# A change to a kernel

A Trainium2 kernel in Tile. Each change is traced through the code before it is run; then its result is given, and at the end why.

## The inputs

From the reference program:

~~~python
kernel_name = 'mk_xattn_seq_d4_seqx_r4_e0be34'
~~~

The reference program's inputs, by name, type and shape:

~~~text
x: float32 [16, 100, 256]
ctx_1024: float32 [16, 361, 256]
L0_xattn_sa_q_W: float32 [256, 256]
L0_xattn_sa_q_b: float32 [256]
L0_xattn_sa_k_W: float32 [256, 256]
L0_xattn_sa_k_b: float32 [256]
L0_xattn_sa_v_W: float32 [256, 256]
L0_xattn_sa_v_b: float32 [256]
L0_xattn_ca_q_W: float32 [256, 256]
L0_xattn_ca_q_b: float32 [256]
L0_xattn_ca_k_W: float32 [256, 256]
L0_xattn_ca_k_b: float32 [256]
L0_xattn_ca_v_W: float32 [256, 256]
L0_xattn_ca_v_b: float32 [256]
L0_xattn_m_Wq: float32 [16, 16, 256]
L0_xattn_m_bq: float32 [16, 16]
L0_xattn_m_Wk: float32 [16, 16, 256]
L0_xattn_m_bk: float32 [16, 16]
L0_xattn_m_Wv: float32 [16, 16, 256]
L0_xattn_m_bv: float32 [16, 16]
L0_xattn_m_Wo: float32 [256, 256]
L0_xattn_m_bo: float32 [256]
L0_xattn_c_Wq: float32 [16, 16, 256]
L0_xattn_c_bq: float32 [16, 16]
L0_xattn_c_Wk: float32 [16, 16, 256]
L0_xattn_c_bk: float32 [16, 16]
L0_xattn_c_Wv: float32 [16, 16, 256]
L0_xattn_c_bv: float32 [16, 16]
L0_xattn_c_Wo: float32 [256, 256]
L0_xattn_c_bo: float32 [256]
L0_xattn_ff_W1: float32 [1024, 256]
L0_xattn_ff_b1: float32 [1024]
L0_xattn_ff_W2: float32 [256, 1024]
L0_xattn_ff_b2: float32 [256]
L0_xattn_ln1_g: float32 [256]
L0_xattn_ln1_b: float32 [256]
L0_xattn_ln2_g: float32 [256]
L0_xattn_ln2_b: float32 [256]
L0_xattn_ln3_g: float32 [256]
L0_xattn_ln3_b: float32 [256]
L1_xattn_sa_wq: float32 [256, 256]
L1_xattn_sa_wk: float32 [256, 256]
L1_xattn_sa_wv: float32 [256, 256]
L1_xattn_sa_wo: float32 [256, 256]
L1_xattn_samlp_wg: float32 [256, 1024]
L1_xattn_samlp_wu: float32 [256, 1024]
L1_xattn_samlp_wd: float32 [1024, 256]
L1_xattn_ca_wq: float32 [256, 256]
L1_xattn_ca_wk: float32 [256, 256]
L1_xattn_ca_wv: float32 [256, 256]
L1_xattn_ca_wo: float32 [256, 256]
L1_xattn_camlp_wg: float32 [256, 1024]
L1_xattn_camlp_wu: float32 [256, 1024]
L1_xattn_camlp_wd: float32 [1024, 256]
L2_xattn_norm1_scale: float32 [256]
L2_xattn_norm2_scale: float32 [256]
L2_xattn_Wq: float32 [256, 256]
L2_xattn_bq: float32 [256]
L2_xattn_Wk: float32 [256, 256]
L2_xattn_bk: float32 [256]
L2_xattn_Wv: float32 [256, 256]
L2_xattn_bv: float32 [256]
L2_xattn_Wz: float32 [256, 256]
L2_xattn_bz: float32 [256]
L2_xattn_Wgz: float32 [256, 256]
L2_xattn_bgz: float32 [256]
L2_xattn_Wgh: float32 [256, 256]
L2_xattn_bgh: float32 [256]
L2_xattn_Wg1: float32 [256, 64]
L2_xattn_bg1: float32 [64]
L2_xattn_Wg2: float32 [64, 256]
L2_xattn_bg2: float32 [256]
L2_xattn_Wgc1: float32 [256, 64]
L2_xattn_bgc1: float32 [64]
L2_xattn_Wgc2: float32 [64, 256]
L2_xattn_bgc2: float32 [256]
L2_xattn_Awq: float32 [256, 256]
L2_xattn_abq: float32 [256]
L2_xattn_Awk: float32 [256, 256]
L2_xattn_abk: float32 [256]
L2_xattn_Awv: float32 [256, 256]
L2_xattn_abv: float32 [256]
L2_xattn_Awo: float32 [256, 256]
L2_xattn_abo: float32 [256]
L2_xattn_Wf1: float32 [256, 1024]
L2_xattn_bf1: float32 [1024]
L2_xattn_Wf2: float32 [1024, 256]
L2_xattn_bf2: float32 [256]
L3_xattn_trans_W: float32 [512, 256]
L3_xattn_trans_b: float32 [256]
~~~

## The kernel

This version passes the check below. Parts that the changes do not touch are left out, as marked.

~~~python
import math
from contextlib import ExitStack, contextmanager
import concourse.bass as bass
import concourse.tile as tile
from concourse import mybir
from concourse.masks import make_identity
from concourse._compat import with_exitstack
F32 = mybir.dt.float32
F32R = mybir.dt.float32r
BF16 = mybir.dt.bfloat16
AF = mybir.ActivationFunctionType
ALU = mybir.AluOpType
AX = mybir.AxisListType
PSUM = bass.MemoryType.PSUM
DRAM = bass.MemoryType.DRAM
P = 128
NB, S, T, D = 16, 100, 361, 256
TC, NTC = 121, 3
TP = TC * NTC
TE = T + 1
TX = 364
FF = 1024
NG, GB = 4, 4
GT = GB * S
NEG = -1.0e30
VECS = [
# ... lines 27 to 34 left out
VCOL, NVEC = {}, 0
# ... lines 36 to 39 left out
def tile_chain(ctx: ExitStack, tc: tile.TileContext, a: dict, out: bass.AP):
    nc = tc.nc
    E = mybir.EngineType
    ctx.enter_context(tc.manual_schedule(engines={E.PE, E.DVE, E.Activation, E.Pool}))
    const = ctx.enter_context(tc.tile_pool(name="const", bufs=1))
    small = ctx.enter_context(tc.tile_pool(name="small", bufs=4))
    dram = ctx.enter_context(tc.tile_pool(name="dram", bufs=2, space=DRAM))
    stage = ctx.enter_context(tc.tile_pool(name="stage", bufs=3))
    pairs = ctx.enter_context(tc.tile_pool(name="pairs", bufs=4))
    tmp = ctx.enter_context(tc.tile_pool(name="tmp", bufs=3))
    att = ctx.enter_context(tc.tile_pool(name="att", bufs=2))
    with tc.tile_pool(name="warm", bufs=1, space=PSUM) as wps, tc.tile_pool(name="warm_s", bufs=1) as wsb:
        one = wsb.tile([P, 512], BF16, name="one")
        nc.vector.memset(one, 1.0)
        junk = wps.tile([P, 512], F32, name="junk")
        for _ in range(8):
            nc.tensor.matmul(junk, lhsT=one[:, :P], rhs=one, start=True, stop=True)
    vec = const.tile([P, NVEC], F32, name="vec")
    nc.sync.dma_start(vec, a["vecs"])
    def vcol(name, c, rows=P):
        k = VCOL[name] + c
        return vec[:rows, k : k + 1]
    def vspan(name, n, rows=P):
        k = VCOL[name]
        return vec[:rows, k : k + n]
    xT = a["xT"].rearrange("(c p) t -> p c t", p=P)
    xs = []
    for g in range(NG):
        xs.append(const.tile([P, 2, GT], F32, name=f"x{g}"))
    def load_x(g):
        nc.sync.dma_start(xs[g], xT[:, :, g * GT : (g + 1) * GT])
    ident = const.tile([P, P], F32, name="ident")
    make_identity(nc, ident)
    identb = const.tile([S, S], BF16, name="identb")
    nc.gpsimd.tensor_copy(identb, ident[:S, :S])
    ones = const.tile([P, P], F32, name="ones")
    nc.gpsimd.memset(ones, 1.0 / D)
    eps5 = const.tile([P, 1], F32, name="eps5")
    nc.gpsimd.memset(eps5, 1e-5)
    eps6 = const.tile([P, 1], F32, name="eps6")
    nc.gpsimd.memset(eps6, 1e-6)
    zero = tmp.tile([S, 4, S], F32, tag="t3", name="zero")
    nc.gpsimd.memset(zero, 0.0)
    nc.gpsimd.affine_select(
        out=zero, in_=zero, compare_op=ALU.is_ge, fill=NEG, base=0, pattern=[[0, 4], [-1, S]], channel_multiplier=1
    )
    sel4 = tmp.tile([P, 4], F32, tag="t1", name="sel4")
    nc.gpsimd.memset(sel4, 1.0)
    nc.gpsimd.affine_select(
        out=sel4, in_=sel4, compare_op=ALU.is_ge, fill=0.0, base=0, pattern=[[-32, 4]], channel_multiplier=1
    )
    nc.gpsimd.affine_select(
        out=sel4, in_=sel4, compare_op=ALU.is_ge, fill=0.0, base=15, pattern=[[32, 4]], channel_multiplier=-1
    )
    parity = const.tile([P, 2], F32, name="parity")
    nc.vector.tensor_reduce(parity[:, 0:1], sel4, AX.X, ALU.add)
    nc.vector.tensor_scalar(parity[:, 1:2], parity[:, 0:1], -1.0, 1.0, ALU.mult, ALU.add)
    cnt = const.tile([S, 112], F32, name="cnt")
    nc.gpsimd.memset(cnt, 1.0)
    nc.gpsimd.memset(cnt[:, 16:32], 0.0)
    cnt16 = [cnt[:, 0:32], cnt[:, 16:48]]
    cnt64 = cnt[:, 48:112]
    pexp = [const.tile([S, 4 * S], F32, name=f"P{i}") for i in range(6)]
    vals = []
    for i in range(2):
        t = const.tile([TC, NTC, 512], F32, name=f"va{i}")
        nc.gpsimd.memset(t, 0.0)
        vals.append(t)
    vals4 = [t[:, :, i * D : (i + 1) * D] for t in vals for i in range(2)]
    turns = {}
    def turn(key, of):
        turns[key] = turns.get(key, -1) + 1
        return of[turns[key] % len(of)]
    def wide(v):
        return bass.AP(tensor=v.tensor, offset=v.offset, ap=[list(v.ap[0]), [64, 8], [48, 2], [1, 16]])
    made = [0]
    class Flow:
        def __init__(self):
            self.q, self.side, self.got = [], [], {}
            self.ups = 0
        def put(self, key, gen):
            (self.side if key[0] in ("w", "r") else self.q).append((key, gen))
        def tailed(self):
            return bool(self.q) and self.q[0][0][0] == "t"
        def front(self, key, gen):
            self.q.insert(1 if self.tailed() else 0, (key, gen))
        def step(self, item):
            key, gen = item
            try:
                return next(gen)
            except StopIteration as r:
                (self.side if item in self.side else self.q).remove(item)
                self.got[key] = r.value
                return "end"
        def free(self, k):
            group = self.q[k][0][1]
            return self.q[k][0][0] == "kv" or all(o[0] == "kv" or o[1] != group for o, _ in self.q[:k])
        def fill(self, n=1):
            for _ in range(n):
                for item in list(self.side):
                    self.step(item)
                k = 0
                while k < len(self.q):
                    if not self.free(k):
                        k += 1
                        continue
# ... lines 146 to 151 left out
        def find(self, key):
            return next(i for i in self.side + self.q if i[0] == key)
        def need(self, key):
            while key not in self.got:
                item = self.find(key)
                if item in self.q and not self.free(self.q.index(item)):
                    item = next(i for i in self.q if i[0][0] != "kv" and i[0][1] == key[1])
                self.step(item)
            return self.got.pop(key)
        def upto(self, key, some, n):
            while len(some) < n:
                self.step(self.find(key))
        def among(self, key):
            while self.tailed():
                self.fill()
                if key not in self.got:
                    self.step(self.find(key))
        def finish(self, key):
            while any(o == key for o, _ in self.q):
                self.step(self.find(key))
        def end(self, kind):
            while any(o[0] == kind for o, _ in self.q):
                self.step(next(i for i in self.q if i[0][0] == kind))
        def drain(self):
            while self.q or self.side:
                self.fill()
    flow = Flow()
    class Coming:
        def __init__(self, key, some=None, at=0):
            self.key, self.some, self.at = key, [] if some is None else some, at
        def __getitem__(self, i):
            flow.upto(self.key, self.some, self.at + i + 1)
            return self.some[self.at + i]
        def __len__(self):
            return len(self.some)
        def append(self, t):
            self.some.append(t)
        def behind(self, at):
            return Coming(self.key, self.some, at)
    SETS = {
# ... lines 192 to 197 left out
    NOSYNC = mybir.DependencyInfo(mybir.DependencyClass.NoSync, mybir.DependencyReason.DATA)
    table = {"set": None, "load": None, "used": []}
    def look_up(out_, in_, func, among=("ln", "gelu", "gelut", "silu"), **kw):
        if table["set"] not in (among if func == AF.Exp else SETS) or func not in SETS[table["set"]][1]:
            table["set"] = next(n for n in among if func in SETS[n][1])
            load = nc.scalar.preload_act_table_set(SETS[table["set"]][0]).ins
            for i in table["used"][-16:]:
                tc.add_manual_dep(load, i.name, NOSYNC, reason="table")
            table["load"], table["used"] = load, []
        with tc.issue_after(table["load"]):
            table["used"].append(nc.scalar.activation(out_, in_, func, **kw).ins)
    NPT = 6
    def clear_pads():
        for t in pexp:
            nc.gpsimd.memset(t[:, T:TP], 0.0)
    REST = "rest"
    def mm(dst, ps):
        made[0] += 1
        n = len(ps)
        for i, (l, r) in enumerate(ps):
            nc.tensor.matmul(dst, lhsT=l, rhs=r, start=i == 0, stop=i == n - 1)
    def mm3(dst, ps, first=True, last=True):
        made[0] += 1
        ms = []
        for (lh, ll), (rh, rl) in ps:
            ms += [(lh, rh), (lh, rl), (ll, rh)]
        n = len(ms)
        for i, (l, r) in enumerate(ms):
            nc.tensor.matmul(dst, lhsT=l, rhs=r, start=first and i == 0, stop=last and i == n - 1)
    def part(t, *i):
        return t[:, 0][(slice(None),) + i], t[:, 1][(slice(None),) + i]
    def split(hi, lo, src, fast=False):
        nc.vector.tensor_copy(hi, src)
        if fast:
            nc.vector.tensor_tensor(lo, src, hi, ALU.subtract)
        else:
            nc.gpsimd.tensor_tensor(lo, src, hi, ALU.subtract)
    def split_ps(hi, lo, src, bias=None, scale=None):
        if bias is not None:
            nc.scalar.activation(hi, src, AF.Identity, bias=bias)
            nc.vector.scalar_tensor_tensor(lo, src, bias, hi, ALU.add, ALU.subtract)
        else:
            s = 1.0 if scale is None else scale
            nc.scalar.activation(hi, src, AF.Copy, scale=s)
            nc.vector.scalar_tensor_tensor(lo, src, s, hi, ALU.mult, ALU.subtract)
    def split_by(hi, lo, src, bias=None, scale=None):
        f = tmp.tile([P, GT], F32, tag="t1", name="f1")[:, : src.shape[-1]]
        if bias is not None:
            nc.scalar.activation(f, src, AF.Identity, bias=bias)
        else:
            nc.scalar.activation(f, src, AF.Copy, scale=1.0 if scale is None else scale)
        nc.gpsimd.tensor_copy(hi, f)
        nc.gpsimd.tensor_tensor(lo, f, hi, ALU.subtract)
    def pair(tag="xp", pool=None, name="xp"):
        return (pool or pairs).tile([P, 2, 2, GT], F32R, tag=tag, name=name)
    def split_x(x, light=False):
        t = pair()
        for c in range(2):
            if light:
                nc.gpsimd.tensor_copy(t[:, 0, c, :], x[:, c, :])
                nc.gpsimd.tensor_tensor(t[:, 1, c, :], x[:, c, :], t[:, 0, c, :], ALU.subtract)
            else:
                split(t[:, 0, c, :], t[:, 1, c, :], x[:, c, :], True)
        return t
    def gcols(t):
        return lambda k: part(t, k, slice(None))
    flip = [0]
    def unit_tile(wp):
        return wp.tile([P, 2, 2, D], F32R, tag="w", name="w")
    def stage_tile(n):
        return stage.tile([P, 2, TX], F32, tag="raw", name="raw")[:, :, :n]
    def load_raw(view):
        raw = stage_tile(D)
        nc.sync.dma_start(raw, view.rearrange("(c p) n -> p c n", p=P))
        return raw
    def unit(t, raw, scale):
        nc.gpsimd.tensor_scalar(raw, raw, scale, None, ALU.mult)
        nc.gpsimd.tensor_copy(t[:, 0], raw)
        nc.gpsimd.tensor_tensor(t[:, 1], raw, t[:, 0], ALU.subtract)
    def bring(jobs, to, every, when=None, high=None):
        while when is not None and not when():
            yield REST
        ahead = []
        for job in jobs + [None]:
            if job is not None:
                ahead.append((job, load_raw(job[1])))
            if len(ahead) == 2 or job is None:
                (wp, _, scale), raw = ahead.pop(0)
                while wp == []:
                    yield REST
                t = unit_tile(wp[0] if isinstance(wp, list) else wp)
                if scale is not None:
                    nc.gpsimd.tensor_scalar(raw, raw, scale, None, ALU.mult)
                if high == "ACT":
                    nc.scalar.copy(t[:, 0], raw)
                else:
                    (nc.vector if high == "DVE" else nc.gpsimd).tensor_copy(t[:, 0], raw)
                nc.gpsimd.tensor_tensor(t[:, 1], raw, t[:, 0], ALU.subtract)
                to.append(t)
            for _ in range(every):
                yield REST
    def up_jobs(wp, name):
        return [(wp, a[name][:, j * D : (j + 1) * D], None) for j in range(FF // D)]
    def down_jobs(wp, name):
        return [(wp, a[name][j * D : (j + 1) * D, :], None) for j in range(FF // D)]
    def wcols(w, k, c):
        return part(w, k, slice(c * P, (c + 1) * P))
    def fuse(ps, t, left, right, n=D, at=0, scale=None):
        for ci in range(2):
            b = ps.tile([P, 512], F32, tag="mm", name="fuse_ps")
            mm(b[:, :n], [(left[:, k, ci * P : (ci + 1) * P], right[:, k, :n]) for k in range(2)])
            split_ps(t[:, 0, ci, at : at + n], t[:, 1, ci, at : at + n], b[:, :n], scale=scale)
    def fuse_bias(ps, dst, w, v, add, chunks, rows=P, at=0):
        b = ps.tile([P, 512], F32, tag="mm", name="fuseb_ps")
        for c in range(chunks):
            mm(b[at : at + rows, c : c + 1], [(w[:, k, c * P : c * P + rows], v(k)) for k in range(2)])
        nc.vector.tensor_tensor(dst[at : at + rows, :chunks], b[at : at + rows, :chunks], add, ALU.add)
    def linear(ps, w, x, to, tag="mm"):
        for c in range(2):
            b = ps.tile([P, 512], F32, tag=tag, name="lin_ps")
            mm3(b[:, :GT], [(wcols(w, k, c), x(k)) for k in range(2)])
            to(c, b[:, :GT])
            yield
    def out_residual(ps, w, o, x, bias):
        def to(c, b):
            if bias is None:
                nc.vector.tensor_tensor(x[:, c, :], b, x[:, c, :], ALU.add)
            else:
                nc.vector.scalar_tensor_tensor(x[:, c, :], b, bias(c), x[:, c, :], ALU.add, ALU.add)
        yield from linear(ps, w, gcols(o), to)
    def urgent(gen):
        while True:
            with tc.high_priority():
                try:
                    next(gen)
                except StopIteration as r:
                    return r.value
            yield
    def run(gen):
        for _ in gen:
            pass
    def rstd_of(ps, src, eps, light=False):
        sq = tmp.tile([P, 2, GT], F32, tag="t3", name="sq")
        if light:
            nc.gpsimd.tensor_tensor(sq, src, src, ALU.mult)
        else:
            nc.scalar.activation(sq, src, AF.Square)
        (nc.gpsimd if light else nc.vector).tensor_tensor(sq[:, 0, :], sq[:, 0, :], sq[:, 1, :], ALU.add)
        yield REST
        yield REST
        v = ps.tile([P, 512], F32, tag="mm", name="var_ps")
        mm(v[:, :GT], [(ones, sq[:, 0, :])])
        r = tmp.tile([P, GT], F32, tag="t1", name="rstd")
        look_up(r, v[:, :GT], AF.Ln, bias=eps)
        look_up(r, r, AF.Exp, scale=-0.5)
        yield
        return r, sq
    def layernorm(ps, x, gname, bname, light=False):
        xa = tmp.tile([P, GT], F32, tag="t1", name="xa")
        (nc.gpsimd if light else nc.vector).tensor_tensor(xa, x[:, 0, :], x[:, 1, :], ALU.add)
        yield REST
        yield REST
        m = ps.tile([P, 512], F32, tag="mm", name="mean_ps")
        mm(m[:, :GT], [(ones, xa)])
        xc = tmp.tile([P, 2, GT], F32, tag="t3", name="xc")
        for c in range(2):
            nc.vector.tensor_tensor(xc[:, c, :], x[:, c, :], m[:, :GT], ALU.subtract)
        yield
        rstd, _ = yield from rstd_of(ps, xc, eps5, light)
        for c in range(2):
            nc.vector.scalar_tensor_tensor(xc[:, c, :], xc[:, c, :], vcol(gname, c), rstd, ALU.mult, ALU.mult)
            nc.gpsimd.tensor_scalar(x[:, c, :], xc[:, c, :], vcol(bname, c), None, ALU.add)
            yield
    def rmsnorm(ps, x, sname, pool=None, place=None):
        rstd, n = yield from rstd_of(ps, x, eps6)
        while place is not None and not place():
            yield REST
        t = pair("lq", pool) if pool else pair()
        for c in range(2):
            nc.vector.scalar_tensor_tensor(n[:, c, :], x[:, c, :], vcol(sname, c), rstd, ALU.mult, ALU.mult)
            split(t[:, 0, c, :], t[:, 1, c, :], n[:, c, :], fast=c == 0)
        yield
        return t
    def to_dram(src, n, tag):
        dr = dram.tile([2, D, n], F32, tag=tag, name=tag)
        nc.sync.dma_start(
            dr.rearrange("l (c p) t -> p (l c) t", p=P), src[:, :, :, :n].rearrange("p a b t -> p (a b) t").bitcast(F32)
        )
        return dr
    def project(ps, w, x, bias=None, pool=None, by=split_by):
        t = pair(pool[1], pool[0], "lq") if pool else pair("kc", att, "kc")
        yield from linear(
            ps, w, x, lambda c, b: by(t[:, 0, c, :], t[:, 1, c, :], b, None if bias is None else bias(c))
        )
        return t
    twos = []
    def project_two(ps, w, x, bias, light=False):
        t = twos[0].tile([P, 2, 2, 2, GT], F32R, tag="two", name="two")
        def to(c, b):
            f = tmp.tile([P, GT], F32, tag="t1", name="f2")
            nc.scalar.activation(f, b, AF.Identity, bias=bias(c))
            for i in range(2):
                nc.vector.tensor_scalar(t[:, 0, c, i, :], f, parity[:, i : i + 1], None, ALU.mult)
            if not light:
                for i in range(2):
                    nc.vector.scalar_tensor_tensor(
                        t[:, 1, c, i, :], f, parity[:, i : i + 1], t[:, 0, c, i, :], ALU.mult, ALU.subtract
                    )
                return
            for i in range(2):
                nc.gpsimd.tensor_tensor(f, f, t[:, 0, c, i, :], ALU.subtract)
            for i in range(2):
                nc.gpsimd.tensor_scalar(t[:, 1, c, i, :], f, parity[:, i : i + 1], None, ALU.mult)
        yield from linear(ps, w, x, to)
        return t
    def recips(ps, sums, nh, rests):
        e = D // nh
        for _ in range(rests):
            yield REST
        rs = small.tile([S, nh, 1], F32, tag="rs", name="rs")
        nc.vector.reciprocal(rs[:, :, 0], sums[:, :nh])
        yield REST
        rx = att.tile([S, nh, e], F32, tag="rx", name="rx")
        nc.scalar.copy(rx, rs.to_broadcast([S, nh, e]))
        rf = rx.rearrange("p h e -> p (h e)")
        yield REST
        yield REST
        tp = ps.tile([P, 512], F32, tag="mm", name="rT_ps")
        made[0] += 1
        for c in range(2):
            nc.tensor.transpose(tp[:, c * S : (c + 1) * S], rf[:, c * P : (c + 1) * P], ident[:S, :S])
        rT = att.tile([P, 2 * S], F32, tag="rT", name="rT")
        nc.scalar.copy(rT, tp[:, : 2 * S])
        return rT
    def split_o(of, oP, bl):
        sl = slice(bl * S, (bl + 1) * S)
        nc.gpsimd.tensor_copy(oP[:, 0, :, sl], of)
        nc.gpsimd.tensor_tensor(oP[:, 1, :, sl], of, oP[:, 0, :, sl], ALU.subtract)
    def head_units(nh):
        if nh == 16:
            return [[8 * c + i + 2 * j for j in range(4)] for c in range(2) for i in range(2)]
        return [list(range(4 * u, 4 * u + 4)) for u in range(nh // 4)]
    def place(h, nh):
        if nh == 16:
            c, i, j = h // 8, h % 2, (h % 8) // 2
            return c, slice(32 * j, 32 * j + 32), slice(32 * h, 32 * h + 32), i == 0, i == 1
        e = D // nh
        c, j = h * e // P, (h * e) % P
        return c, slice(j, j + e), slice(h * e, (h + 1) * e), True, True
    def values(o, hs, nh, va, rows, pT, n, alone=False):
        if nh == 4 and len(hs) == 4:
            for u in range(2):
# ... lines 450 to 459 left out
    def evac(dst, src, act):
        if act:
            nc.scalar.copy(dst, src)
        else:
            nc.vector.tensor_copy(dst, src)
    def cross_phase(ps, nh, pro, load_kv, score, epi, plan, after=None, started=False, beat=None, late=None, **sets):
# ... lines 466 to 468 left out
        N = len(seq)
        kv, q, of, pts, pTs, total, scs, nms = {}, {}, {}, {}, {}, {}, {}, {}
        done, ended = [-1], []
        def kv_of(b):
            flow.front(
                ("kv", b), load_kv(b, lambda: nh != 16 or done[0] >= b - 2 and all(o[0] != "t" for o, _ in flow.q))
            )
        if not started:
            flow.put(("q", 0), pro(0))
            kv_of(0)
        def scores(n):
            b, u = seq[n]
            g, bl = b // GB, b % GB
            if u == 0:
                if bl == 0:
                    q[g] = flow.need(("q", g))
                    q[g, "o"] = pair(name="oP")
                    if g + 1 < NG:
                        flow.put(("q", g + 1), pro(g + 1))
                    elif after is not None:
                        after()
                kv[b] = flow.need(("kv", b))
                if b + 1 < NB:
                    kv_of(b + 1)
                total[b] = small.tile([S, 16], F32, tag="sums", name="sums")
            scs[n] = [ps.tile([P, 512], F32, tag="sc", name="sc") for _ in range(4)]
            score(q[g], bl, kv[b][0], units[u], scs[n])
        def high(n, i):
            nms[n, i] = nm = small.tile([S, 1], F32, tag="nm1", name="nm1", bufs=6)
            nc.vector.tensor_reduce(nm, scs[n][i][:S, :T], AX.X, ALU.max, negate=True)
        def soft(n, i):
            b, u = seq[n]
            h = units[u][i]
            pts[n, i] = pt = turn("P", pexp)
            look_up(
                pt[:, :T], scs[n][i][:S, :T], AF.Exp, **sets, bias=nms.pop((n, i)), accum_out=total[b][:, h : h + 1]
            )
            if i == 3:
                scs.pop(n)
                if u == nu - 1:
                    flow.put(("r", b), recips(ps, total.pop(b), nh, plan[plan.index("D") :].count("m")))
        def turned(n, *heads, tag="tp"):
            tps = []
            for i, _ in heads:
                pt = pts.pop((n, i))
                tp = ps.tile([P, 512], F32, tag=tag, name="pT_ps")
                made[0] += 1
                for c in range(NTC):
                    nc.tensor.transpose(tp[:TC, c * S : (c + 1) * S], pt[:, c * TC : (c + 1) * TC], ident[:S, :S])
                tps.append(tp)
            for (i, act), tp in zip(heads, tps):
                pTs[n, i] = pT = att.tile([P, 4 * S], F32, tag="pT", name="pT", bufs=NPT)
                evac(pT[:TC, : NTC * S], tp[:TC, : NTC * S], act)
        def weigh(n):
            b, u = seq[n]
            g, bl = b // GB, b % GB
            if u == 0:
                of[b] = att.tile([P, 2, S], F32, tag="of", name="of")
            o = ps.tile([P, 512], F32, tag="o", name="o_ps")
# ... lines 528 to 531 left out
            elif nh == 16 and u % 2:
                nc.vector.tensor_tensor(of[b][:, u // 2], o[:, :S], of[b][:, u // 2], ALU.add)
            else:
                nc.vector.tensor_copy(of[b][:, u // 2 if nh == 16 else u], o[:, :S])
            for i in range(4):
                pTs.pop((n, i))
            if u == nu - 1:
                kv.pop(b)
                done[0] = b
                ended.append(b)
        def finish():
            if not ended:
                return
            b = ended.pop()
            g, bl = b // GB, b % GB
            rT = flow.need(("r", b))
            f = of.pop(b)
            nc.gpsimd.tensor_tensor(f, f, rT.rearrange("p (c s) -> p c s", c=2), ALU.mult)
            split_o(f, q[g, "o"], bl)
            if bl == GB - 1:
                flow.put(("e", g), epi(g, q[g, "o"]))
# ... lines 553 to 580 left out
        def tail():
            weigh(N - 2)
            yield
            finish()
            turned(N - 1, (2, False), tag="mm")
            yield
            turned(N - 1, (3, True), tag="mm")
            yield
            weigh(N - 1)
            finish()
            yield
# ... lines 592 to 595 left out
    def split_context():
        view = a["ctxT"].rearrange("(c p) t -> p c t", p=P)
        for b in range(NB):
            raw = stage_tile(TX)
            nc.sync.dma_start(raw, view[:, :, b * TX : (b + 1) * TX])
            yield
            cx = att.tile([P, 2, 2, TX], F32R, tag="cx", name="cx")
            nc.gpsimd.tensor_copy(cx[:, 0], raw)
            nc.gpsimd.tensor_tensor(cx[:, 1], raw, cx[:, 0], ALU.subtract)
            cparts.append(to_dram(cx, TX, f"cx{b}"))
    def load_context(b, pool=None):
        cx = (pool or att).tile([P, 2, 2, TX], F32R, tag="cx", name="cx")
        nc.sync.dma_start(
            cx.bitcast(F32), cparts[b].rearrange("l (c p) t -> p l c t", p=P)
        )
        return cx
    def context_kv(ps, b, wk, wv, kbias, nh, free, by=split_by):
# ... lines 613 to 615 left out
        for c in range(2):
            q = ps.tile([P, 512], F32, tag="mm", name="k_ps")
# ... lines 618 to 623 left out
        for c in range(NTC):
            q = ps.tile([P, 512], F32, tag="mm", name="v_ps")
# ... lines 626 to 634 left out
    PRODUCTS = ((0, 0), (0, 1), (1, 0))
# ... lines 636 to 653 left out
    def self_phase(ps, nh, pro, w, score, epi, mask=None, beside=None, after=None, started=False):
# ... lines 655 to 658 left out
        N = len(seq)
        q, outs, va, piece, pts = {}, {}, {}, {}, {}
        def scores(n):
# ... lines 662 to 671 left out
            scs = [ps.tile([P, 512], F32, tag="sc", name="sc") for _ in range(2)]
# ... lines 673 to 679 left out
        def soft(n, scs):
            b, u = seq[n]
            for j, sc in enumerate(scs):
                hs = banks[2 * u + j]
                s3 = sc[:S, : m * S].rearrange("p (a s) -> p a s", a=m)
                nm = small.tile([S, 4], F32, tag="nm", name="nm", bufs=6)
# ... lines 686 to 698 left out
        def turned(n, j, tag="tp"):
            b, u = seq[n]
            pt = pts.pop((n, j))
            tp = ps.tile([P, 512], F32, tag=tag, name="pT_ps")
            made[0] += 1
            for i in range(m):
                nc.tensor.transpose(tp[:S, i * S : (i + 1) * S], pt[:, i * S : (i + 1) * S], ident[:S, :S])
            pT = att.tile([P, 4 * S], F32, tag="pT", name="pT", bufs=NPT)
            evac(pT[:S, : m * S], tp[:S, : m * S], True)
            for i, h in enumerate(banks[2 * u + j]):
                piece[b, h] = pT[:S, i * S : (i + 1) * S]
        def weigh(b):
            g, bl = b // GB, b % GB
            o = ps.tile([P, 512], F32, tag="o", name="o_ps")
# ... lines 713 to 726 left out
            r = att.tile([P, 2, S], F32, tag="rT", name="rT")
            nc.scalar.copy(r, o[:, 2 * S : 4 * S].rearrange("p (c s) -> p c s", c=2))
            of = att.tile([P, 2, S], F32, tag="of", name="of")
            nc.scalar.copy(of, o[:, : 2 * S].rearrange("p (c s) -> p c s", c=2))
            nc.vector.reciprocal(r, r)
            nc.gpsimd.tensor_tensor(of, of, r, ALU.mult)
            split_o(of, q[g, "o"], bl)
            if bl == GB - 1:
                flow.put(("e", g), epi(g, q[g, "o"]))
        def self_v(b):
            X, bl = q[b // GB][0], b % GB
            sl = slice(bl * S, (bl + 1) * S)
            v = va[b] = turn("va", vals)
            p = ps.tile([P, 512], F32, tag="mm", name="v_ps")
            mm3(p[:S, :D], [(part(X, k, sl), part(w["v"], k, slice(0, D))) for k in range(2)])
            if nh == 16:
                evac(wide(v[:S, 0, :]), p[:S, :D].rearrange("p (a i e) -> p a i e", i=2, e=16), True)
            else:
                evac(v[:S, 0, :D], p[:S, :D], True)
        if not started:
            flow.put(("q", 0), pro(0))
        for n in range(N):
# ... lines 749 to 754 left out
            soft(n, scs)
            flow.fill()
            if n >= 1 and seq[n - 1][1] == ng - 1:
                weigh(seq[n - 1][0])
            if beside is not None and n % 2 == 0:
                next(beside, None)
            if ng == 1 or n % 4 == 3:
                flow.fill()
        for _ in beside or ():
            pass
        def tail():
            turned(N - 1, 0, "mm")
            yield
            turned(N - 1, 1, "mm")
            yield
            weigh(NB - 1)
            yield
        flow.front(("t", None), tail())
    def hidden_split(hp, kk, h):
        split(hp[:, 0, kk, :], hp[:, 1, kk, :], h, fast=kk == 0)
    def ff_phase(ps, pro, up, w2, b2, after=None, done=None, started=False, ending=None):
        nj = FF // D
        if not started:
            flow.front(("x", 0), pro(0))
            flow.step(flow.find(("x", 0)))
        acc = {}
        def down(g, j, hp):
            if j == 0:
                acc[g] = [ps.tile([P, 512], F32, tag="tp", name="down_ps") for _ in range(2)]
            for c in range(2):
                mm3(
                    acc[g][c][:, :GT], [(wcols(w2[j], kk, c), part(hp, kk, slice(None))) for kk in range(2)],
                    first=j == 0, last=j == nj - 1,
                )
            if j == nj - 1:
                x = xs[g]
                for c, b in enumerate(acc.pop(g)):
                    if b2 is None:
                        nc.vector.tensor_tensor(x[:, c, :], b[:, :GT], x[:, c, :], ALU.add)
                    else:
                        nc.vector.scalar_tensor_tensor(
                            x[:, c, :], b[:, :GT], vcol(b2, c), x[:, c, :], ALU.add, ALU.add
                        )
                if done is not None:
                    done(g)
        before = None
        for g in range(NG):
            if g == 0 and started:
                flow.among(("x", 0))
            X = flow.need(("x", g))
            if g == 0:
                flow.fill(2 * flow.tailed())
            if g == NG - 2:
                flow.end("t")
            if g + 1 < NG:
                flow.put(("x", g + 1), pro(g + 1))
            for j in range(nj):
                hp = pair(name="hp")
                flow.ups = g * nj + j + 1
                for kk in range(2):
                    h = tmp.tile([P, GT], F32, tag="t1", name="hid")
                    up(X, j, kk, h)
                    hidden_split(hp, kk, h)
                    flow.fill()
                if before is not None:
                    down(*before)
                before = (g, j, hp)
                if g == NG - 1 and j == 0 and after is not None:
                    after()
        flow.fill()
        if ending is not None:
            ending()
        flow.fill()
        down(*before)
    def gelu_up(ps, func, w1, b1):
        def up(X, j, kk, h):
            b = ps.tile([P, 512], F32, tag="sc", name="up_ps")
            mm3(b[:, :GT], [(wcols(w1[j], k, kk), part(X, k, slice(None))) for k in range(2)])
            look_up(h, b[:, :GT], func, bias=vcol(b1, 2 * j + kk))
        return up
    def swiglu_up(ps, wg, wu):
        def up(X, j, kk, h):
            bs = []
            for w in (wg, wu):
                b = ps.tile([P, 512], F32, tag="sc", name="up_ps")
                mm3(b[:, :GT], [(wcols(w[j], k, kk), part(X, k, slice(None))) for k in range(2)])
                bs.append(b)
            look_up(h, bs[0][:, :GT], AF.Silu)
            nc.vector.tensor_tensor(h, h, bs[1][:, :GT], ALU.mult)
        return up
    class Ps:
        wide = True
        two = False
        def __init__(self):
            self.p = {
                t: ctx.enter_context(tc.tile_pool(name=f"ps_{t}", bufs=n, space=PSUM))
                for t, n in (("sc", 4), ("sx", 1), ("tp", 1), ("mm", 1), ("o", 1))
            }
        def tile(self, shape, dt, tag, name):
            if tag == "tp" and self.wide:
                tag = turn("tp", ("tp", "sx"))
            if tag == "mm" and self.two:
                tag = turn("mm", ("mm", "o"))
            return self.p[tag].tile(shape, dt, tag=tag, name=name)
    ps = Ps()
    st_lw, st_lw1, st_wc = ExitStack(), ExitStack(), ExitStack()
    ctx.enter_context(st_lw)
    ctx.enter_context(st_wc)
    with ExitStack() as st:
        wp = st.enter_context(tc.tile_pool(name="wa", bufs=8))
        st_first, st_fw = ExitStack(), ExitStack()
        twos.append(st_first.enter_context(tc.tile_pool(name="twos", bufs=2, side="right")))
        mask = st_first.enter_context(tc.tile_pool(name="mask", bufs=1, side="right")).tile([S, 4, S], BF16, name="mask")
        fw = st_fw.enter_context(tc.tile_pool(name="fw", bufs=3, side="right"))
        nc.gpsimd.tensor_copy(mask, zero)
        bias0 = const.tile([P, 16], F32, name="bias0")
        def attention0(pre, m, at, w, bs, raws):
            for i, x in enumerate("qkv"):
                raw, nxt = next(raws), next(raws)
                yield
                w[x] = unit_tile(wp)
                fuse(ps, w[x], raw, nxt, scale=1.0 / 16.0 if x == "q" else None)
                t = bias0[:, at + 2 * i : at + 2 * i + 2]
                fuse_bias(ps, t, nxt, lambda k: vcol(f"{pre}_{x}_b", k), vspan(f"{m}_b{x}", 2), 2)
                if x == "q":
                    nc.vector.tensor_scalar(t, t, 1.0 / 16.0, None, ALU.mult)
                bs[x] = lambda c, t=t: t[:, c : c + 1]
                yield
            raw = next(raws)
            yield
            w["o"] = unit_tile(wp)
            nc.scalar.activation(w["o"][:, 0], raw, AF.Copy)
            nc.gpsimd.tensor_tensor(w["o"][:, 1], raw, w["o"][:, 0], ALU.subtract)
            t = bias0[:, at + 6 : at + 8]
            fuse_bias(ps, t, raw, lambda k: bs["v"](k), vspan(f"{m}_bo", 2), 2)
            bs["o"] = lambda c: t[:, c : c + 1]
            yield
        def names0(pre, m):
            return [f"L0_{p}" for x in "qkv" for p in (f"{pre}_{x}_W", f"{m}_W{x}T")] + [f"L0_{m}_WoT"]
        early = []
        for i, n in enumerate(names0("sa", "m")):
            if i % 3 == 0:
                t = fw.tile([P, 4 * GT], F32R, tag="st", name="st")
            early.append(t[:, i % 3 * 2 * D : (i % 3 + 1) * 2 * D].rearrange("p (c n) -> p c n", c=2).bitcast(F32))
            nc.sync.dma_start(early[-1], a[n].rearrange("(c p) n -> p c n", p=P))
            if i in (1, 3):
                load_x(i // 2)
        w, bs, wc, bc = {}, {}, {}, {}
        first = attention0("sa", "m", 0, w, bs, iter(early))
        def split_gen(g):
            yield REST
            return split_x(xs[g])
        def pro_s0(g):
            X = split_x(xs[g])
            yield REST
            q = yield from project(ps, w["q"], gcols(X), bs["q"])
            return X, q, (yield from project_two(ps, w["k"], gcols(X), bs["k"]))
        def score0(q, bl, u, scs):
            _, q, k = q
            sl = slice(bl * S, (bl + 1) * S)
            for c in range(2):
                for n, (lq, lk) in enumerate(PRODUCTS):
                    for j, sc in enumerate(scs):
                        r = slice(64 * u + 32 * j, 64 * u + 32 * j + 32)
                        nc.tensor.matmul(
                            sc[:S, 2 * c * S : 2 * (c + 1) * S].rearrange("p (i s) -> p i s", i=2),
                            lhsT=q[r, lq, c, sl], rhs=k[r, lk, c, :, sl],
                            start=False, stop=c == 1 and n == 2,
                        )
        past = []
        def epi_s0(g, oP):
            yield REST
            yield from out_residual(ps, w["o"], oP, xs[g], bs["o"])
            past.append(("s0", g))
            yield from layernorm(ps, xs[g], "ln1_g", "ln1_b")
        def pro_c0(g):
            X = split_x(xs[g], g > 0)
            yield REST
            return (yield from project_two(ps, wc["q"], gcols(X), bc["q"], g > 0))
        def epi_c0(g, oP):
            yield REST
            yield from out_residual(ps, wc["o"], oP, xs[g], bc["o"])
            past.append(("c0", g))
            yield from layernorm(ps, xs[g], "ln2_g", "ln2_b", g + 1 < NG)
        def beside():
            ctx_parts = split_context()
            ca = attention0("ca", "c", 8, wc, bc, (load_raw(a[n]) for n in names0("ca", "c")))
            load_x(2)
            load_x(3)
            yield from itertools.islice(ctx_parts, 2)
            for _ in range(8):
                next(ca)
                yield from itertools.islice(ctx_parts, 1)
            yield from ctx_parts
        flow.put(("q", 0), pro_s0(0))
        ps.two = True
        for n in (0, 2, 2, 0):
            next(first)
            next(first)
            flow.fill(n)
        flow.fill()
        st_fw.close()
        wx = st.enter_context(tc.tile_pool(name="wx", bufs=4, reuse_waits="tile"))
        opened = []
        def kv_c0(b, free):
            return context_kv(ps, b, wc["k"], wc["v"], bc["k"], 16, free)
        def first_c0():
            flow.put(("q", 0), pro_c0(0))
            flow.put(("kv", 0), kv_c0(0, lambda: opened))
        self_phase(ps, 16, pro_s0, w, score0, epi_s0, mask, beside=beside(), after=first_c0, started=True)
        opened.append(True)
        ff0 = Coming(("w", "ff0"))
        flow.put(
# ... lines 968 to 971 left out
        w1, w2 = ff0, ff0.behind(4)
        st_first.close()
        lq = st_lw.enter_context(tc.tile_pool(name="lq", bufs=2, side="right", reuse_waits="tile"))
        lw = st_lw1.enter_context(tc.tile_pool(name="lw", bufs=4, side="right", reuse_waits="tile"))
        def attention1(pre):
            return [(lw, a[f"L1_{pre}_w{x}"], 0.125 if x == "q" else None) for x in "qkvo"]
        sa, wu, wg, wd, ca, w12 = (Coming(("w", k)) for k in ("sa", "wu", "wg", "wd", "ca", "w12"))
        def pro_s1(g):
            flow.finish(("l", g))
            X = split_x(xs[g])
            yield REST
            q = yield from project(ps, sa[0], gcols(X), pool=(lq, "lq"))
            k = yield from project(ps, sa[1], gcols(X))
            return X, q, k
        def epi1(w, name):
            def epi(g, oP):
                yield REST
                yield from out_residual(ps, w() if callable(w) else w, oP, xs[g], None)
                past.append((name, g))
            return epi
        flow.put(("w", "sa"), bring(attention1("sa"), sa, 4, high="ACT"))
# ... lines 993 to 1001 left out
        def score1(Xqk, bl, u, scs):
            _, q, k = Xqk
            sl = slice(bl * S, (bl + 1) * S)
            for c in range(2):
                for n, (lq, lk) in enumerate(PRODUCTS):
                    for j, sc in enumerate(scs):
                        r = slice(64 * j, 64 * j + 64)
                        nc.tensor.matmul(
                            sc[:S, c * S : (c + 1) * S], lhsT=q[r, lq, c, sl], rhs=k[r, lk, c, sl],
                            start=n == 0, stop=n == 2,
                        )
# ... lines 1013 to 1015 left out
        def pro_c1(g):
            X = split_x(xs[g], True)
            yield REST
            return (yield from project(ps, ca[0], gcols(X), pool=(lq, "lq")))
        def kv_c1(b, free):
            return context_kv(ps, b, ca[1], ca[2], None, 4, free)
        def first_c1():
            flow.put(("q", 0), pro_c1(0))
            flow.put(("kv", 0), kv_c1(0, lambda: True))
        flow.put(("w", "ca"), bring(attention1("ca"), ca, 3, lambda: ("s1", NG - 1) in past, "ACT"))
        ff_phase(ps, split_gen, swiglu_up(ps, wg, wu), wd, None, after=first_c1)
# ... lines 1027 to 1037 left out
        sw = const.tile([P, 16], F32, name="sw")
# ... lines 1039 to 1041 left out
        def prepare2():
            while ("c1", NG - 1) not in past:
                yield REST
            wz, wzz, wqh, wv1 = (unit_tile(lw) for _ in range(4))
# ... lines 1046 to 1049 left out
            for i, (wn, w1n, bn, b1n) in enumerate((("WzT", "Wg1", "bz", "bg1"), ("WkT", "Wgc1", "bk", "bgc1"))):
                raw = load_raw(a[f"L2_{wn}"])
                nxt = stage_tile(64)
                nc.sync.dma_start(nxt, a[f"L2_{w1n}"].rearrange("(c p) n -> p c n", p=P))
                wgz = load_raw(a["L2_Wgz"]) if i == 0 else None
                yield REST
# ... lines 1056 to 1059 left out
                if i == 0:
                    fuse(ps, wzz, raw, wgz)
                    fuse_bias(ps, bgz, wgz, lambda k: vcol("bz", k), vspan("bgz", 2), 2)
                    nc.vector.tensor_tensor(bgz, bgz, vspan("bgh", 2), ALU.add)
                    yield
            raw = load_raw(a["L2_Wz"])
            yield REST
            yield REST
            unit(wz, raw, 0.5)
            nc.vector.tensor_scalar(bz, vspan("bz", 2), 0.5, None, ALU.mult)
            g2raw = stage_tile(D)[:, 0, :]
            nc.sync.dma_start(g2raw[:64], a["L2_Wg2"])
            nc.sync.dma_start(g2raw[64:], a["L2_Wgc2"])
            yield REST
            yield REST
            split(wg2[:, 0, :], wg2[:, 1, :], g2raw)
            nc.vector.tensor_scalar(half2[:, 0:2], vspan("bg2", 2), 0.5, None, ALU.mult)
            nc.vector.tensor_scalar(half2[:, 2:4], vspan("bgc2", 2), 0.5, None, ALU.mult)
            yield REST
            raw, nxt = load_raw(a["L2_WqT"]), load_raw(a["L2_Awq"])
# ... lines 1080 to 1103 left out
    with ExitStack() as st2:
        wbp = st2.enter_context(tc.tile_pool(name="wb", bufs=3, reuse_waits="tile"))
        st_l2 = st2.enter_context(ExitStack())
        l2 = st_l2.enter_context(tc.tile_pool(name="l2", bufs=1, reuse_waits="tile"))
        zt = l2.tile([P, 2, NB, S], F32, name="zt")
        gt = l2.tile([P, 2, NB, S], F32, name="gt")
        ht = l2.tile([P, 2, NB, S], F32, name="ht")
        def grp(t, c, g):
            return t[:, c, g * GB : (g + 1) * GB, :].rearrange("p b s -> p (b s)")
# ... lines 1113 to 1117 left out
        def prep(g):
# ... lines 1119 to 1128 left out
            b = ps.tile([P, 512], F32, tag="mm", name="g1_ps")
            mm3(b[:, :GT], [(part(wg1, k, slice(None)), xg(k)) for k in range(2)])
            h = tmp.tile([P, GT], F32, tag="t1", name="gh")
            look_up(h, b[:, :GT], AF.Gelu_apprx_tanh, bias=bg1)
            hp = tmp.tile([P, 2, GT], F32R, tag="t3", name="gp")
# ... lines 1134 to 1137 left out
            for c in range(2):
                cs = slice(c * P, (c + 1) * P)
                bs = [ps.tile([P, 512], F32, tag="sc", name="g2_ps") for _ in range(2)]
# ... lines 1141 to 1148 left out
                for i in range(2):
                    t = tmp.tile([P, GT], F32, tag="t1", name="th")
# ... lines 1151 to 1163 left out
        ps.wide = False
        wgh = load_raw(a["L2_Wgh"])
        WIDE = 6
        def scan():
            th = small.tile([P, 2, NB], F32, tag="th", name="th", bufs=2)
# ... lines 1169 to 1171 left out
            for t in range(1, S):
                n = min(t, WIDE)
                b = ps.tile([P, 512], F32, tag="sx", name="h_ps")
# ... lines 1175 to 1182 left out
                da = small.tile([P, 2, NB], F32, tag="da", name="da", bufs=2)
                nc.vector.scalar_tensor_tensor(da, h, -0.5, zt[:, :, :, t], ALU.mult, ALU.add)
                db = small.tile([P, 2, NB], F32, tag="db", name="db", bufs=2)
                nc.gpsimd.tensor_tensor(db, h, gt[:, :, :, t], ALU.mult)
                nc.gpsimd.tensor_tensor(db, db, zt[:, :, :, t], ALU.add)
                u = small.tile([P, 2, NB], F32, tag="u", name="u", bufs=2)
                nc.vector.tensor_tensor(u, v[:, :, :, n - 1], ht[:, :, :, t], ALU.add)
                th = small.tile([P, 2, NB], F32, tag="th", name="th", bufs=2)
# ... lines 1191 to 1196 left out
        def step():
            gone[0] += 1
            with tc.high_priority():
                next(steps, None)
        EARLY = 76
        def add_h(g, c, lo, hi):
            x = xs[g][:, c, :].rearrange("p (b s) -> p b s", b=GB)[:, :, lo:hi]
            nc.vector.tensor_tensor(x, x, ht[:, c, g * GB : (g + 1) * GB, lo:hi], ALU.add)
        def add_early():
            while gone[0] < EARLY:
                yield REST
            for g in range(NG):
                for c in range(2):
                    add_h(g, c, 0, EARLY)
                    yield REST
# ... lines 1212 to 1214 left out
        def pro_c2(g):
            yield from out_residual(ps, wv1, Xs[g], xs[g], lambda c: bo2[:, c : c + 1])
            q = yield from project(ps, wqh, gcols(Xs[g]), lambda c: bqh[:, c : c + 1], pool=(lq, "lq"), by=split_ps)
            if g == NG - 1:
                st_lw1.close()
                wc1 = st_wc.enter_context(tc.tile_pool(name="wc1", bufs=4, side="right", reuse_waits="tile"))
                flow.put(("w", "ff2"), bring(up_jobs(wc1, "L2_Wf1"), ff2, 4))
            return q
        wc2 = []
        def kv_c2(b, free):
            t = yield from context_kv(ps, b, awk, awv, lambda c: vcol("abk", c), 8, free, split_ps)
            if b == NB - 1:
                jobs = down_jobs(wbp, "L2_Wf2")[:2] + down_jobs(wc2, "L2_Wf2")[2:]
                flow.put(("w", "w2"), bring(jobs, w2, 2, high="ACT"))
            return t
# ... lines 1230 to 1236 left out
        def epi2(g, oP):
            yield REST
            yield from out_residual(ps, awo, oP, xs[g], None)
        def norm2(g):
            return (yield from rmsnorm(ps, xs[g], "norm2_scale"))
        def late():
            for _ in steps:
                pass
            ps.wide = True
            for g in range(NG):
                for c in range(2):
                    add_h(g, c, EARLY, S)
            n0 = norm2(0)
            next(n0)
            flow.put(("x", 0), n0)
# ... lines 1252 to 1256 left out
        wc2.append(st2.enter_context(tc.tile_pool(name="wc2", bufs=4, reuse_waits="tile")))
        ctp = st2.enter_context(tc.tile_pool(name="ctp", bufs=3, reuse_waits="tile"))
        wt = []
        cx3, ct3 = [], {}
        def ahead3(b):
            if b < NB:
                cx3.append(load_context(b, ctp))
        def last_in():
            yield from bring(
                [(wc2[0], a["L3_W"][i * D : (i + 1) * D, :], None) for i in range(2)], wt, 3, lambda: len(w2) == 4
            )
            ahead3(0)
            yield REST
            ahead3(1)
# ... lines 1271 to 1279 left out
        def soft3(b):
# ... lines 1281 to 1285 left out
            ct3[b] = ctp.tile([TC, NTC, D], F32, tag="ct", name="ct")
            nc.sync.dma_start(ct3[b], a["ctxp"][b].rearrange("(c p) d -> p c d", p=TC))
            sl = slice(bl * S, (bl + 1) * S)
            sc = ps.tile([P, 512], F32, tag="sc", name="sc")
            mm3(sc[:S, :TE], [(part(X3[g], k, sl), part(cx, k, slice(0, TE))) for k in range(2)])
            nm = small.tile([S, 4], F32, tag="nm", name="nm", bufs=6)
# ... lines 1292 to 1296 left out
        def turned3(b):
            pt = pt3.pop(b)
            tp = ps.tile([P, 512], F32, tag="tp", name="pT_ps")
            for c in range(NTC):
                nc.tensor.transpose(tp[:TC, c * S : (c + 1) * S], pt[:, c * TC : (c + 1) * TC], ident[:S, :S])
            pT = pT3[b] = att.tile([P, 4 * S], F32, tag="pT", name="pT", bufs=NPT)
            evac(pT[:TC, : NTC * S], tp[:TC, : NTC * S], True)
        def weigh3(b):
# ... lines 1305 to 1308 left out
            o = ps.tile([P, 512], F32, tag="o", name="ti_ps")
# ... lines 1310 to 1318 left out
        def last(g):
            X, ti = X3.pop(g), ti3.pop(g)
            yield REST
            y = tmp.tile([P, 2, GT], F32, tag="t3", name="y")
            for c in range(2):
                b = ps.tile([P, 512], F32, tag="mm", name="y_ps")
# ... lines 1325 to 1333 left out
        ps.two = False
# ... lines 1335 to 1349 left out
    def f(name):
        return np.asarray(i[name])
    def col(v, n):
        v = v.reshape(-1)
        p = np.zeros((n * P,), np.float32)
        p[: v.size] = v
        return p.reshape(n, P).T
    def vec(name):
        for pre in ("L0_xattn_", "L2_xattn_", "L3_xattn_"):
            if pre + name in i:
                v = f(pre + name)
                if name == "bgc1":
                    return np.concatenate([np.zeros((64,), np.float32), v])
                return v.reshape(-1)
        raise KeyError(name)
# ... lines 1365 to 1389 left out
def kernel(**inputs):
# ... lines 1391 to 1396 left out
    for name, v in _lay_out(inputs).items():
        arrays[f"in_{name}"] = v
        aps[name] = nc.dram_tensor(f"in_{name}", v.shape, mybir.dt.from_np(v.dtype), kind="ExternalInput").ap()
    out = nc.dram_tensor("out_0", (D, NB * S), F32, kind="ExternalOutput").ap()
# ... lines 1401 to 1405 left out
~~~

## The check

Each version is built for the chip and then run in the instruction-level simulator with its race detector on. The run must end, and the outputs must be finite and agree with the reference within bounds. A version can fail by a data race, a semaphore race, a deadlock, NaN or inf, wrong values, a read of memory that it has not written, or a refusal by the build. The simulator fills memory that was never written with NaN and refuses most reads of bytes that still belong to an earlier tile. Tile gives a tile its slot at its first write; tiles of one tag take their slots in the order in which the code first writes them, while other ready work may be reordered; a deadlock over slots is found when the kernel is built. The race detector takes semaphore waits and drains, with what follows from them, as order. Queue order serves between TensorE's matmuls and transposes, except in the row-tile case below; on another engine it does not order a compute instruction's write after an earlier compute instruction's read, whatever the distance. It also counts as data races, when nothing orders them, two engines on one PSUM bank and 32-partition quadrant, reads included; two matmuls from different row tiles of one tiling mode into one bank and quadrant; and two Pool instructions in which different Q7 cores both read or both write the same 16 partitions, the cores being counted from each operand's start partition. A wait on an engine's compute instruction covers its earlier compute instructions. Most reads of SBUF or PSUM bytes last written under another tensor's name are refused, padding included.

## Change 1, to the kernel above

~~~diff
--- before.py
+++ after.py
@@ -83,17 +83,6 @@
     nc.gpsimd.affine_select(
         out=zero, in_=zero, compare_op=ALU.is_ge, fill=NEG, base=0, pattern=[[0, 4], [-1, S]], channel_multiplier=1
     )
-    sel4 = tmp.tile([P, 4], F32, tag="t1", name="sel4")
-    nc.gpsimd.memset(sel4, 1.0)
-    nc.gpsimd.affine_select(
-        out=sel4, in_=sel4, compare_op=ALU.is_ge, fill=0.0, base=0, pattern=[[-32, 4]], channel_multiplier=1
-    )
-    nc.gpsimd.affine_select(
-        out=sel4, in_=sel4, compare_op=ALU.is_ge, fill=0.0, base=15, pattern=[[32, 4]], channel_multiplier=-1
-    )
-    parity = const.tile([P, 2], F32, name="parity")
-    nc.vector.tensor_reduce(parity[:, 0:1], sel4, AX.X, ALU.add)
-    nc.vector.tensor_scalar(parity[:, 1:2], parity[:, 0:1], -1.0, 1.0, ALU.mult, ALU.add)
     cnt = const.tile([S, 112], F32, name="cnt")
     nc.gpsimd.memset(cnt, 1.0)
     nc.gpsimd.memset(cnt[:, 16:32], 0.0)
@@ -391,24 +380,15 @@
         )
         return t
     twos = []
-    def project_two(ps, w, x, bias, light=False):
-        t = twos[0].tile([P, 2, 2, 2, GT], F32R, tag="two", name="two")
-        def to(c, b):
-            f = tmp.tile([P, GT], F32, tag="t1", name="f2")
-            nc.scalar.activation(f, b, AF.Identity, bias=bias(c))
-            for i in range(2):
-                nc.vector.tensor_scalar(t[:, 0, c, i, :], f, parity[:, i : i + 1], None, ALU.mult)
-            if not light:
-                for i in range(2):
-                    nc.vector.scalar_tensor_tensor(
-                        t[:, 1, c, i, :], f, parity[:, i : i + 1], t[:, 0, c, i, :], ALU.mult, ALU.subtract
-                    )
-                return
-            for i in range(2):
-                nc.gpsimd.tensor_tensor(f, f, t[:, 0, c, i, :], ALU.subtract)
-            for i in range(2):
-                nc.gpsimd.tensor_scalar(t[:, 1, c, i, :], f, parity[:, i : i + 1], None, ALU.mult)
-        yield from linear(ps, w, x, to)
+    def project_two(ps, w, x, bias, by):
+        s = yield from project(ps, w, x, bias, (pairs, "xp"), by)
+        t = turn("two", twos)
+        for i in range(2):
+            for j in range(P // 32):
+                r = slice(32 * j + 16 * i, 32 * j + 16 * i + 16)
+                nc.sync.dma_start(t[r, :, :, i, :].bitcast(F32), s[r].bitcast(F32))
+        yield REST
+        yield REST
         return t
     def recips(ps, sums, nh, rests):
         e = D // nh
@@ -863,7 +843,10 @@
     with ExitStack() as st:
         wp = st.enter_context(tc.tile_pool(name="wa", bufs=8))
         st_first, st_fw = ExitStack(), ExitStack()
-        twos.append(st_first.enter_context(tc.tile_pool(name="twos", bufs=2, side="right")))
+        twop = st_first.enter_context(tc.tile_pool(name="twos", bufs=2, side="right"))
+        for _ in range(2):
+            twos.append(twop.tile([P, 2, 2, 2, GT], F32R, tag="two", name="two"))
+            nc.gpsimd.memset(twos[-1].bitcast(F32), 0.0)
         mask = st_first.enter_context(tc.tile_pool(name="mask", bufs=1, side="right")).tile([S, 4, S], BF16, name="mask")
         fw = st_fw.enter_context(tc.tile_pool(name="fw", bufs=3, side="right"))
         nc.gpsimd.tensor_copy(mask, zero)
@@ -908,7 +891,7 @@
             X = split_x(xs[g])
             yield REST
             q = yield from project(ps, w["q"], gcols(X), bs["q"])
-            return X, q, (yield from project_two(ps, w["k"], gcols(X), bs["k"]))
+            return X, q, (yield from project_two(ps, w["k"], gcols(X), bs["k"], split_ps))
         def score0(q, bl, u, scs):
             _, q, k = q
             sl = slice(bl * S, (bl + 1) * S)
@@ -930,7 +913,7 @@
         def pro_c0(g):
             X = split_x(xs[g], g > 0)
             yield REST
-            return (yield from project_two(ps, wc["q"], gcols(X), bc["q"], g > 0))
+            return (yield from project_two(ps, wc["q"], gcols(X), bc["q"], split_by))
         def epi_c0(g, oP):
             yield REST
             yield from out_residual(ps, wc["o"], oP, xs[g], bc["o"])
~~~

### Trace

**1. Hunks in order.**
- - Setup hunk: drops `sel4` (tag "t1") and the const `parity` with their Pool and Vector writers.
- `project_two` hunk: the product now lands in a `pair` of pool `pairs`, tag "xp" (bufs=4), called `s` here. Eight DMAs then copy 16-row strips of `s` into a standing tile chosen by `turn("two", twos)`. Two rests follow.
- `twos` hunk: two standing tiles [128, 2, 2, 2, 400] are made once and zeroed by Pool.
- `pro_s0` passes `split_ps`.
- `pro_c0` passes `split_by`.

**2. Removed `parity`.** Outside its own setup, its only readers in the printed lines were in the old `project_two`. It was 1 where p % 32 < 16 (from `[-32, 4]`, `base=15`) in column 0 and the complement in column 1. The new strips are `slice(32 * j + 16 * i, 32 * j + 16 * i + 16)`. For i=0 they are rows 0–15, 32–47, 64–79 and 96–111. For i=1 they are 16–31, 48–63, 80–95 and 112–127. The selection is the same, with both hi and lo copied, since `s[r]` carries all of [2, 2, 400].

**3. Are the complementary rows written?** `nc.gpsimd.memset(twos[-1].bitcast(F32), 0.0)` writes all 128 rows under the tile's own name before any DMA. Later calls on the same tile rewrite exactly the same strips, because i and j do not depend on g. Zeros therefore persist, and no unwritten byte is read.

**4. Shapes and legality.** The destination `t[r, :, :, i, :]` is [16, 2, 2, 400] with steps 1600, 800, 1, and `s[r]` is [16, 2, 2, 400]. Partitions come from dim 0 on both sides. DMA into an F32R tile through `bitcast(F32)` already occurs in `load_context`. `split_ps` with a bias reads one PSUM tensor per Vector instruction and one on ScalarE. `split_by` gives Pool only `f`, `hi` and `lo`, all in SBUF. Each operand is legal for its engine.

**5. Reuse of the two standing tiles.** Self groups 0, 1, 2, 3 take indices 0, 1, 0, 1, and cross group 0 takes 0 again. The prologue for g+2 writes the tile that group g's scores read. It is queued only once group g+1 has started, so all reads of group g precede those writes in program order. Tile tracks the standing tile's reads and writes and inserts waits. The Trainium skill's DMA page says queue placement does not order dependent DMAs and that the completion semaphore does; Tile's waits are of that kind. No race appears.

**6. Space.** `twos` still has two buffers of the same shape, and `s` adds no buffer to `pairs`. Space does not grow.

**7. Slots of tag "xp".** Users of these four slots in the self phase are `X = split_x(xs[g])`, `oP` (`pair(name="oP")`) and now `s`. The lifetimes are:
- `X(g)`: from the prologue until the last `self_v(b)` of group g, since `pro_s0` returns X and `self_v` reads `q[b // GB][0]`.
- `oP(g)`: from `split_o` for the first batch of g until the matmuls of `out_residual` in `epi_s0(g)`.
- `s(g)`: from the first `split_ps` to the end of its eight DMAs.

Does the maximum stay at four?

**8. First trip, g=0.** Before the loop, X0 and s0 are written, and s0 is finished after its DMAs. While pro(1) runs, X0, oP0, X1 and s1 can be live. That is four, which fits.

**9. Middle trip, g=1.** For nh=16 there are four banks of four heads and two banks per unit, so two units per batch: n = 2b + u. `weigh(b)` runs at n = 2b + 2, after that iteration's `flow.fill()`. A second fill comes at `n % 4 == 3`. The put of `("q", g + 1)` lies in left-out lines 662–671. The printed `cross_phase` does it at bl == 0, u == 0, and that place is used here as the assumption. The end of `fill` is also left out; the step assumed is that a rest passes to the next item and a real step ends the fill.
- n=8: pro(2) is put; fill writes X2 and meets its REST. `weigh(3)` then completes oP0 and appends `("e", 0)` behind pro(2).
- n=9: fill runs q's c=0.
- n=10: fill runs q's c=1. `weigh(4)` then calls `split_o`, the first write of oP1.
- n=11: fill resumes pro(2), enters `project_two`, and does the first write of s2.

**10. Who holds slots at that write?**
- oP0: its readers are in `epi_s0(0)`, still queued behind pro(2).
- X1: `self_v` still has later batches of group 1 (6 and 7) to read.
- - oP1: just written, and read by the matmuls of `out_residual` only after batch 7.
- X2: returned for group 2.

All four slots are taken and s2 is the fifth tile. s1 is already free, so it does not help. Without `s` the count at this point is four, exactly `bufs=4`; the old product went to its own pool `twos`.

**11. Could a holder be released anyway?** s2's first writer is `nc.scalar.activation(hi, src, AF.Identity, bias=bias)`. ScalarE, PE, DVE and Pool are under `manual_schedule`, so their program order is kept. oP0 needs the PE matmuls of `epi_s0(0)`, which come after later scores and transposes. Those transposes read exponentials that ScalarE makes after the blocked activation. PE cannot reach the release, and ScalarE cannot pass. The cycle closes, and a slot cycle is found when the kernel is built.

**12. Does the queue let the epilogue go first?** `free` would let `("e", 0)` run beside `("q", 2)`, as their groups differ. But `put` appends, and between X2 and s2 `pro_s0` has only one rest, taken at n=8 before `("e", 0)` exists. The two linear steps of q yield plain values. Only a different unseen order of the put or the fill would run the epilogue first.

**13. Cross phase.** `pro_c0` does not keep X, so oP(g-1), oP(g), X(g+1) and s(g+1) make four. At the handover (n=24 onward) oP3's first write may have to wait for Xc's matmuls, and Xc's slot can then serve it. A slot cycle there is unlikely.

**14. Forecast.** Values, zeros, legality and DMA order hold. The leading fault is the extra "xp" tile: s2 needs a fifth slot of four while oP0's readers come later in program order. The remaining doubt is the left-out put and fill lines. The expected first failure is a deadlock over slots at build.

Verdict before the run: it deadlocks (chance of passing: 24 in 100).

### Result

The version deadlocked.

~~~text
DeadlockException: Deadlock detected!
Tile raw_1313 (needed by I-1314, InstDMACopy from kernel.py::580) is waiting for a slot of tag 'raw' (without tag= or offset=, a tile's tag is its name) of pool 'stage' (bufs=3); all of that tag's slots are held by raw_1144, raw_1304, raw_1306.
Tile lq_1194 (needed by I-1202, InstActivation from kernel.py::226) is waiting for a slot of tag 'xp' of pool 'pairs' (bufs=4); all of that tag's slots are held by oP_299, oP_870, xp_329, xp_911.
Tile o_ps_1263 (needed by I-1264, InstMatmult from kernel.py::436) is waiting for a slot of tag 'o' of pool 'ps_o' (bufs=1); all of that tag's slots are held by lin_ps_1204.
If the tiles on a line above must be live at the same time, raise bufs= for their tag or give some of them another tag.
  line 1384, in kernel: with _tile.TileContext(nc, schedule_with_timeline_sim=True) as tc:
~~~

## Trying a fix

Step 10 found it: `lq_1194` is s2, named "lq" by `project`; its write I-1202, an `InstActivation`, needs a fifth "xp" slot beside oP0, oP1, X1 and X2 (`oP_299`, `oP_870`, `xp_329`, `xp_911`). `raw_1313` and `o_ps_1263`, behind `lin_ps_1204`, likely stall in consequence.

~~~diff
--- before.py
+++ after.py
@@ -382,10 +382,13 @@
     twos = []
     def project_two(ps, w, x, bias, by):
-        s = yield from project(ps, w, x, bias, (pairs, "xp"), by)
         t = turn("two", twos)
-        for i in range(2):
-            for j in range(P // 32):
-                r = slice(32 * j + 16 * i, 32 * j + 16 * i + 16)
-                nc.sync.dma_start(t[r, :, :, i, :].bitcast(F32), s[r].bitcast(F32))
+        def to(c, b):
+            s = tmp.tile([P, 2, GT], F32R, tag="t3", name="s2")
+            by(s[:, 0, :], s[:, 1, :], b, bias(c))
+            for i in range(2):
+                for j in range(P // 32):
+                    r = slice(32 * j + 16 * i, 32 * j + 16 * i + 16)
+                    nc.sync.dma_start(t[r, :, c, i, :].bitcast(F32), s[r].bitcast(F32))
+        yield from linear(ps, w, x, to)
         yield REST
         yield REST
~~~

The product leaves "xp", so at most oP0, oP1, X1 and X2 share its four slots, at the handover too. Each chunk is written and copied out without a yield between, in a "t3" tile of the size already used there, so space does not grow. A layernorm holds `xc` and `sq`, which leaves the third slot of three. The risk is two overlapping layernorms through left-out fill lines, or a fault that the deadlock hid in the strip copies. Chance of passing: 77 in 100.

The patched version passed the check.

The run confirms that s2's extra "xp" tile was the fault and that no hidden fault followed for the check; the patched version was not run on a chip. The patch cures the fault and keeps the strip copies, but gives up one DMA per strip: each call now issues sixteen, eight per chunk. The "t3" count and "at the handover too" rested on left-out fill lines. No other printed place needs mending.

## Why change 1 failed

The rule comes from the code and the message: when all slots of a tag are held, the next tile's first write waits for a release, and at least one of the releases must not itself wait, through data, slots or the fixed engine orders, on that write. Before the change the masked product went straight into its own pool `twos` and its float temporary into "t1", so the "xp" count stayed at four. One link was missing from the trace: `ps.two` alternates "mm" with "o", so the projection's second chunk can hold the single "o" bank. Its evacuation follows the blocked activation on ScalarE, which stops TensorE before it reaches the matmuls that release oP0.

On a chip. The build stops while the instructions are being ordered, so no program exists and nothing reaches a chip.

The trace in hindsight. The forecast was right, and step 10 decided it.

Step 11 stops TensorE through exponentials that ScalarE makes later; the message prints an earlier stop, on the "o" bank, a link the trace left out.

Steps 9 and 12 rested on left-out lines for the put and the end of `fill`. The numbering is consistent with them: I-1202 comes eight numbers after its tile `lq_1194`, and `lin_ps_1204` comes two after I-1202, as two consecutive fills at n=11 would give. Step 13's cross-phase count was never tested: the build of the failing version stopped first, and the patched version keeps the product out of "xp" in both phases.

To carry over. When a change allocates a new temporary from an existing tag, list at its first write every tile of that tag still awaiting a reader, and check whether one of them can be released without waiting, through data, slots or a fixed engine order, on that write. Follow PSUM slots too, since a stalled evacuation can stop TensorE before the release.
